# A change to a kernel

A Trainium2 kernel in raw Bass. Each change is traced through the code before it is run; then its result is given, and at the end why.

## The inputs

From the reference program:

~~~python
kernel_name = 'mk_vit_tower_postln_d2_tok_img1024_r4_68bce4'
~~~

The reference program's inputs, by name, type and shape:

~~~text
x: float32 [16, 3, 96, 96]
L0_tok_W: float32 [768, 256]
L0_tok_b: float32 [256]
L0_attn_Wq: float32 [256, 256]
L0_attn_Wk: float32 [256, 256]
L0_attn_Wv: float32 [256, 256]
L0_attn_Wo: float32 [256, 256]
L0_attn_bo: float32 [256]
L0_attn_rel_emb: float32 [32, 16]
L0_ffn_gate_w: bfloat16 [32, 256]
L0_ffn_bias: float32 [32]
L0_ffn_W1: bfloat16 [32, 256, 128]
L0_ffn_W3: bfloat16 [32, 256, 128]
L0_ffn_W2: bfloat16 [32, 128, 256]
L0_ffn_sw1: bfloat16 [128, 256]
L0_ffn_sw3: bfloat16 [128, 256]
L0_ffn_sw2: bfloat16 [256, 128]
L1_attn_w_qkv: float32 [768, 256]
L1_attn_w_out: float32 [256, 256]
L1_attn_b_out: float32 [256]
L1_ffn_phi_w: float32 [2048, 256]
L1_ffn_phi_b: float32 [2048]
L1_ffn_expert_w: float32 [64, 256, 256]
L1_ffn_expert_b: float32 [64, 256]
~~~

## The kernel

This version passes the check below. Parts that the changes do not touch are left out, as marked.

~~~python
from contextlib import ExitStack
import concourse.bass as bass
from concourse import mybir
ALU = mybir.AluOpType
ACT = mybir.ActivationFunctionType
AX = mybir.AxisListType
F32 = mybir.dt.float32
F16 = mybir.dt.float16
BF16 = mybir.dt.bfloat16
U32 = mybir.dt.uint32
I32 = mybir.dt.int32
P = 128
NIMG, SEQ = 16, 36
TOK = NIMG * SEQ
D = 256
KD = D // P
TILES = -(-TOK // P)
TPAD = TILES * P
LAST = TOK - (TILES - 1) * P
HEADS, DH = 16, 16
HH = HEADS // KD
GROUP = NIMG // 2
GT = GROUP * SEQ
SLOT = 64
PAIRS = NIMG // 2
PATCH_K = 768 // P
NEXP, TOPK, CAP = 32, 4, 256
CHUNKS = [(0, 256), (256, TOK - 256)]
SE, SP = 64, 32
NP_ = SE * SP
NPT = NP_ // P
HALF = NP_ // 2
PAIRS_OF_SLOTS = NPT // 2
EPS = 1e-5
TURNED = ((0, 2 * P), (2 * P, TPAD))
SCALE = DH ** -0.5
MOE_W = 2 * KD * P + D
MOE_CHUNK = 3
PARTS = 4
MOE_LAG = 4
PHI_AT = (3, 6, 9, 12)
BIAS_AT = 10
UNITS = 2 * (NEXP + 1)
EW_SLOTS = 32
C_SCALE = 1024.0
W_SCALE = 256.0
SPLIT = ((0, 0), (0, 1), (1, 0))
EW_DMA = 2
BUCKETS = 32
CF = {}
CB = {}
# ... lines 52 to 56 left out
CF_W = _at
# ... lines 58 to 61 left out
CB_W = _at + _at % 2
class Chain:
    def __init__(self, eng, sem):
        self.eng, self.sem, self.n = eng, sem, 0
    def mark(self, ins):
        ins.then_inc(self.sem, 1)
        self.n += 1
        return self.n
    def need(self, n):
        self.eng.wait_ge(self.sem, n)
    def link(self, ins):
        self.need(self.mark(ins))
def build(nc, a, out):
    ctx = ExitStack()
    with ctx:
        def sb(name, shape, dt=F32):
            return ctx.enter_context(nc.sbuf_tensor("sb_" + name, shape, dt))
        def sem(name):
            return ctx.enter_context(nc.semaphore(name))
        bank = [ctx.enter_context(nc.psum_tensor(f"bank{i}", [P, 512], F32)) for i in range(8)]
# ... lines 82 to 96 left out
        hT = sb("hT", [P, KD, TPAD])
        xhi = sb("xhi", [P, KD, TPAD], F16)
        xlo = sb("xlo", [P, KD, TPAD], F16)
        stats = sb("stats", [P, 8, 6])
        mv = sb("mv", [P, 8, 2])
        ln = sb("ln", [P, 5, 8])
        ew = sb("ew", [P, EW_SLOTS, KD, D])
        moe_slots = -(-(NEXP + 1) * MOE_W // (2 * KD * D))
        ew_first = EW_SLOTS - moe_slots
        moe_w = ew[:, ew_first:, :, :].rearrange("p a b c -> p (a b c)").bitcast(BF16)[:, 0:(NEXP + 1) * MOE_W]
        moe_w = moe_w.rearrange("p (e w) -> p e w", w=MOE_W)
        R1 = 24800
        r1 = sb("r1", [P, R1])
        def carve(at, *shape):
            n = 1
            for s in shape:
                n *= s
            v = r1[:, at:at + n]
            assert at + n <= R1, (at, shape)
            if len(shape) > 1:
                names = "abcdef"[:len(shape)]
                v = v.rearrange("p (" + " ".join(names) + ") -> p " + " ".join(names),
                                **{x: s for x, s in zip(names[1:], shape[1:])})
            return v
        patches = carve(0, PATCH_K, TOK)
        tokw = carve(PATCH_K * TOK, PATCH_K, D)
        BD = carve(0, 4, GROUP, HH, SEQ)
        at = 4 * GROUP * HH * SEQ
        Vbd = carve(at, NIMG, HEADS // 2, 32); at += NIMG * HEADS // 2 * 32
        xTi = carve(at, KD, NIMG, SLOT); at += KD * NIMG * SLOT
        pads = carve(at, 2, KD, NIMG, SLOT); at += 2 * KD * NIMG * SLOT
        oT = carve(at, KD, TPAD); at += KD * TPAD
        low = at
        pad1 = at - KD * TPAD - KD * NIMG * SLOT
        S0 = carve(pad1, 3, HEADS, SEQ)
        bias0 = carve(at, HEADS, SEQ); at += HEADS * SEQ
        Pb = carve(at, 2, HEADS // 2, 2, SLOT); at += 2 * HEADS * SLOT
        PT = carve(at, 2, HEADS // 2, 2, SEQ); at += 2 * HEADS * SEQ
        sm0 = carve(at, 3, 3, HEADS); at += 9 * HEADS
        at = low
        Qs = carve(at, 2, 4, GT); at += 8 * GT
        rt = carve(at, 2, 2, GT)
        E1 = carve(at, 3, 2, 2, 4, SEQ); at += 12 * 4 * SEQ
        dn1 = xhi[:, 0, 0:8 * SEQ].bitcast(F32).rearrange("p (a b) -> p a b", a=2)
        at = 0
        act_s = carve(at, 2, 320); at += 640
        act_p = carve(at, 2, 320); at += 640
        act_m = carve(at, 3, 320); at += 960
        act_r = carve(at, 2, 320); at += 640
        parts = carve(at, PARTS * 3 * 160).bitcast(BF16).rearrange("p (u j n) -> p u j n", u=PARTS, j=3)
        at += PARTS * 3 * 160
        gbc = carve(at, 3, TOK); at += 3 * TOK
        gT = carve(at, TPAD); at += TPAD
        rsc = carve(at, 8, TILES, NEXP); at += 8 * TILES * NEXP
        rmask = carve(at, TILES * NEXP // 2); at += TILES * NEXP // 2
        rmax = carve(at, TILES, 8); at += 8 * TILES
        ridx = carve(at, TILES, 8); at += 8 * TILES
        req = carve(at, TILES, NEXP, TOPK); at += TILES * NEXP * TOPK
        rsum = carve(at, 2, TILES); at += 2 * TILES
        maskb = rmask.bitcast(BF16).rearrange("p (t e) -> p t e", t=TILES)
        at = 0
        L = carve(at, TILES, NP_); at += TILES * NP_
        Eb = carve(at, 3, HALF)
        Dp = carve(at + 3 * HALF, 3 * HALF).bitcast(F16).rearrange("p (b j n) -> p b j n", b=3, j=2)
        CT = carve(at, 2 * NPT * P).bitcast(F16).rearrange("p (b j n t) -> p b j n t", b=2, j=2, n=NPT)
        at += 2 * NPT * P
        ebr = [None, carve(at, NPT // 2, D)]; at += NPT // 2 * D
        XTt = carve(at, 2, 2, KD, P); at += 4 * KD * P
        Yt = carve(at, NPT, D); at += NPT * D
        Yp = r1[:, at - NPT * D:at].bitcast(F16).rearrange("p (n j d) -> p n j d", n=NPT, j=2)
        ebr[0] = carve(at, NPT // 2, D); at += NPT // 2 * D
        smD = carve(at, 2, 2, HALF // SP); at += 4 * HALF // SP
        smC = carve(at, TILES, 3, SP); at += 3 * TILES * SP
        Xs = Yt
        AW_SLOTS, PHI_SLOTS, BIAS_SLOTS = 6, NP_ // D, NP_ // (KD * D)
        LOW = EW_SLOTS - PHI_SLOTS - BIAS_SLOTS - BIAS_SLOTS // 2
        HALF_BIAS = EW_SLOTS - PHI_SLOTS - BIAS_SLOTS // 2
        def slot_floats(e0, e1):
            return ew[:, e0:e1].rearrange("p a b c -> p (a b c)")
        phip = slot_floats(EW_SLOTS - PHI_SLOTS, EW_SLOTS).bitcast(F16).rearrange("p (j k n) -> p j k n", j=2, k=KD)
        phib = slot_floats(LOW, HALF_BIAS)
        phib3 = slot_floats(HALF_BIAS, EW_SLOTS - PHI_SLOTS).bitcast(BF16)
        phi_slots = phi[:, :, :].rearrange("p k n -> p (k n)").rearrange("p (s k h) -> p s k h", k=KD, h=D)
        hp = hT[:, :, :].rearrange("p k n -> p (k n)").bitcast(F16).rearrange("p (t j d) -> p t j d", t=TILES, j=2)
        FIRST = LOW + PHI_SLOTS + AW_SLOTS
        AGAIN = FIRST + EW_SLOTS - LOW
        def expert_at(e, n=1):
            if e < LOW:
                return ew[:, e:e + n]
            if e < LOW + PHI_SLOTS:
                return phi_slots[:, e - LOW:e - LOW + n]
            if e < FIRST:
                return aw[:, e - LOW - PHI_SLOTS:e - LOW - PHI_SLOTS + n]
            if e < AGAIN:
                return ew[:, e - FIRST + LOW:e - FIRST + LOW + n]
            return ew[:, e - AGAIN:e - AGAIN + n]
        gT_dram = nc.dram_tensor("gT_scratch", [NEXP, TOK], F32, kind="Internal").ap()
        S = {}
        def s(name):
            if name not in S:
                S[name] = sem(name)
            return S[name]
        for n in ("ld_bo1 ld_const ld_attn0 ld_attn1 ld_phi ld_phib ld_gate ld_out "
                  "dve_chain").split():
            s(n)
        ld_moe = [sem(f"ld_moe{i}") for i in range(-(-(NEXP + 1) // MOE_CHUNK))]
        ld_ew = [sem(f"ld_ew{i}") for i in range(EW_SLOTS // EW_DMA)]
        ld_patch = [sem(f"ld_patch{i}") for i in range(PATCH_K)]
        ld_g = [sem(f"ld_g{i}") for i in range(3)]
        ld_eb = [sem(f"ld_eb{i}") for i in range(2)]
        for n in ("hT_mm hT_sb h_tr h_res xTi_ok zero_ok bias_mm bias_ok relp_ok "
                  "q_mm q_sb k_mm kbd_ok kbd_act v_mm v_sb_a v_sb_d sc_mm sc_free mx_ok sub_ok exp_ok rs_ok p_ok "
                  "tr_mm pt_ok av_mm oT_ok wo_mm r_ok var_ok std_ok ln_ok lnT_mm lnT_sb "
                  "route_mm route_sc mask_ok pos_mm g_ok gT_mm gT_sb g_st ab_mm silu_ok p1_ok m_ok hi_ok rest_ok "
                  "mid_ok parts_ok w2_used "
                  "qk_mm qk_act rope_ok x1i q1a_ok q1d_ok q1p_ok v1_mm v1_a v1_d s1_mm e1_ok e1m_ok av1_mm o1_ok "
                  "wo1_mm pC l_mm l_sb mD sD eD rD nD xt_mm xt_sb mC sC eC rC nC xln xtan xtT_mm xtT_sb yh_ok yl_ok ct_lo "
                  "phi_hi phi_lo phib_ok dh_ok dl_ok hh_ok hl_ok spare_ok "
                  "yt_mm yt_sb ct_mm ct_sb y_mm y_sb fin_ok hT_zero xhi_ok").split():
            s(n)
        block = ctx.enter_context(nc.Block())
        def tiles(t):
            return P if t < TILES - 1 else LAST
        def rows(b, t):
            return bank[b + t // 2][:, (t % 2) * D:(t % 2 + 1) * D]
        def piece(g, dh):
            return dh * 2 + g
        @block.sync
        def _(sp):
# ... lines 226 to 257 left out
            def load_experts(e0, e1):
                for e in range(e0, e1, EW_DMA):
                    i = e // EW_DMA
                    if i >= len(ld_ew):
                        sp.wait_ge(ld_ew[i % len(ld_ew)], 16)
                    sp.dma_start(expert_at(e, EW_DMA).rearrange("p n k h -> p (n k) h"),
                                 ewd[:, e:e + EW_DMA].rearrange("p n k h -> p (n k) h")).then_inc(ld_ew[i % len(ld_ew)], 16)
            def slot_bias(hf):
                for j in range(4):
                    sp.dma_start(ebr[hf][32 * j:32 * j + 32].rearrange("p n d -> p (n d)"),
                                 a["expert_b"][j, hf * NPT // 2 * D:(hf + 1) * NPT // 2 * D]
                                 .partition_broadcast(32)).then_inc(ld_eb[hf], 16)
            sp.dma_start(phib[0:96, :], a["phi_b"].partition_broadcast(96)).then_inc(s("ld_phib"), 16)
            load_experts(0, LOW)
            sp.wait_ge(s("phi_lo"), 4)
            load_experts(LOW, LOW + PHI_SLOTS)
            sp.wait_ge(s("wo1_mm"), TILES)
            load_experts(LOW + PHI_SLOTS, FIRST)
            slot_bias(0)
            sp.wait_ge(s("l_mm"), 4 * TILES)
# ... lines 278 to 291 left out
        def _(pe):
            mm = nc.tensor.matmul
            def proj(b, w, g, dh, src=hT):
                for k in range(KD):
                    m = mm(bank[b][:, 0:GT], aw[:, w, k, dh * P:(dh + 1) * P], src[:, k, g * GT:(g + 1) * GT],
                           start=(k == 0), stop=(k == KD - 1))
                return m
            def values(w, b, signal, first=0):
                for j in range(2):
                    for k in range(KD):
                        m = mm(bank[first + b][:, j * D:(j + 1) * D],
                               xTi[:, k, 4 * b + 2 * j:4 * b + 2 * j + 2, :].rearrange("p i t -> p (i t)"),
                               aw[:, w, k, :], start=(k == 0), stop=(k == KD - 1), skip_group_check=True)
                m.then_inc(s(signal), 1)
            def out_proj(w, signal):
                for t in range(TILES):
                    for k in range(KD):
                        m = mm(rows(0, t), oT[:, k, t * P:(t + 1) * P], aw[:, w, k, :],
                               start=(k == 0), stop=(k == KD - 1), skip_group_check=True)
                    m.then_inc(s(signal), 1)
            def turn(base):
                for t in range(TILES):
                    pe.wait_ge(s("ln_ok"), base + t + 1)
                    for dh in range(KD):
                        to = bank[3 + dh][:, t * P:(t + 1) * P] if t < 2 else bank[5 + dh][:, (t - 2) * P:(t - 1) * P]
                        m = nc.tensor.transpose(to, h[:, t, dh * P:(dh + 1) * P], ident)
                    if t in (1, TILES - 1):
                        m.then_inc(s("lnT_mm"), 1)
            for k in range(PATCH_K):
                pe.wait_ge(ld_patch[k], 32)
                for dh in range(KD):
                    for g in range(2):
                        m = mm(bank[piece(g, dh)][:, 0:GT], tokw[:, k, dh * P:(dh + 1) * P],
                               patches[:, k, g * GT:(g + 1) * GT], start=(k == 0), stop=(k == PATCH_K - 1))
                        if k == PATCH_K - 1:
                            m.then_inc(s("hT_mm"), 1)
# ... lines 328 to 374 left out
            def turn0(i):
                pe.wait_ge(s("p_ok"), i + 1)
                if i == 0:
                    pe.wait_ge(s("v_sb_a"), 4)
                    pe.wait_ge(s("v_sb_d"), 4)
                if i >= 1:
                    pe.wait_ge(s("pt_ok"), i)
                for hp in range(HEADS // 2):
                    m = nc.tensor.transpose(bank[4 + hp // 4][:, (hp % 4) * P:(hp % 4 + 1) * P],
                                            Pb[:, i % 2, hp].rearrange("p a b -> p (a b)"), ident)
                m.then_inc(s("tr_mm"), 1)
            def apply0(i):
                pe.wait_ge(s("pt_ok"), i + 1)
                if i >= 2:
                    pe.wait_ge(s("oT_ok"), i - 1)
                for im in range(2):
                    for hp in range(HEADS // 2):
                        m = mm(bank[6 + i % 2][32 * (hp % 4):32 * (hp % 4) + 32,
                                              (hp // 4) * 2 * SEQ + im * SEQ:(hp // 4) * 2 * SEQ + (im + 1) * SEQ],
                               Vbd[:, 2 * i + im, hp, :], PT[:, i % 2, hp, im, :],
                               start=True, stop=True, skip_group_check=True)
                m.then_inc(s("av_mm"), 1)
            for i in range(PAIRS + 3):
                if i < PAIRS:
                    scores0(i)
                if i == 1:
                    pe.wait_ge(s("xTi_ok"), 2)
                    for b in range(4):
                        pe.wait_ge(s("kbd_ok"), 1 + b % 2)
                        if b >= 2:
                            pe.wait_ge(s("kbd_act"), b - 1)
                        values(2, b, "v_mm", 4)
                if 2 <= i < PAIRS + 2:
                    turn0(i - 2)
# ... lines 409 to 424 left out
            def queue_places():
                pe.wait_ge(s("mask_ok"), 1)
                for t in range(TILES):
                    for j in range(t + 1):
                        m = mm(bank[7][:, t * NEXP:(t + 1) * NEXP], cbv["before" if j == t else "ones"],
                               maskb[:, j, :], start=(j == 0), stop=(j == t), skip_group_check=True)
                m.then_inc(s("pos_mm"), 1)
            def turn_gates():
                pe.wait_ge(s("g_ok"), 1)
                for t in range(TILES):
                    b, o = (7, t * P) if t < 4 else (0, 0)
                    m = nc.tensor.transpose(bank[b][0:NEXP, o:o + P], rsc[:, 5, t, :], ident)
                m.then_inc(s("gT_mm"), 1)
# ... lines 438 to 440 left out
                pe.wait_ge(ld_moe[e // MOE_CHUNK], 16)
                if u >= 2:
                    pe.wait_ge(s("p1_ok"), u - 1)
                for b in range(2):
                    j = 0
                    for part in (xhi, xlo):
                        for k in range(KD):
                            o = (b * KD + k) * P
                            m = mm(bank[3 + 2 * (u % 2) + b][:, 0:n], moe_w[:, e, o:o + P], part[:, k, t0:t0 + n],
                                   start=(j == 0), stop=(j == 3))
                            j += 1
                m.then_inc(s("ab_mm"), 1)
            def down(u):
                e, ch = u // 2, u % 2
                t0, n = CHUNKS[ch]
                pe.wait_ge(s("parts_ok"), u + 1)
                if u == 0:
                    pe.wait_ge(s("gT_sb"), 2)
                for t in range(t0 // P, -(-(t0 + n) // P)):
                    k = tiles(t)
                    for j in range(3):
                        m = mm(rows(0, t)[0:k], parts[:, u % PARTS, j, t * P - t0:t * P - t0 + k],
                               moe_w[:, e, 2 * KD * P:MOE_W], start=(e == 0 and t % 2 == 0 and j == 0),
                               stop=(e == NEXP and j == 2), skip_group_check=True)
                m.then_inc(s("w2_used"), 1)
            for u in range(UNITS + MOE_LAG):
                if u < UNITS:
                    up(u)
                if u == 1:
                    queue_places()
                    turn_gates()
                if u >= MOE_LAG:
                    down(u - MOE_LAG)
            turn(TILES)
            pe.wait_ge(s("lnT_sb"), 8)
            pe.wait_ge(s("ld_attn1"), 64)
            for n in range(8):
                g, dh = n % 2, (n // 2) % 2
                proj(n, n // 4, g, dh).then_inc(s("qk_mm"), 1)
            pe.wait_ge(s("x1i"), 2)
            for b in range(4):
                pe.wait_ge(s("qk_act"), b + 1)
                values(2, b, "v1_mm")
            def scores1(st):
                u, j = st // 4, st % 4
                g, dh = u // 2, u % 2
                if st == 0:
                    pe.wait_ge(s("rope_ok"), 8)
                    pe.wait_ge(s("qk_act"), 8)
                    pe.wait_ge(s("v1_a"), 4)
                    pe.wait_ge(s("v1_d"), 4)
                if j == 0:
                    pe.wait_ge(s("q1a_ok" if u < 2 else "q1d_ok"), u % 2 + 1)
                    pe.wait_ge(s("q1p_ok"), u + 1)
                if st >= 2:
                    pe.wait_ge(s("e1_ok"), st - 1)
                for kind in range(2):
                    bd = BD[:, 2 * (u % 2) + kind]
                    for im in range(2):
                        for par in range(2):
                            img = 2 * j + im
                            m = mm(bank[2 * (st % 2) + kind][64 * par:64 * par + 64, im * 144:(im + 1) * 144],
                                   pads[:, kind, dh, g * GROUP + img, :],
                                   bd[:, img].rearrange("p (a b) c -> p a b c", b=2)[:, :, par, :],
                                   start=True, stop=True, skip_group_check=True)
                m.then_inc(s("s1_mm"), 1)
            def apply1(st):
                u, j = st // 4, st % 4
                g, dh = u // 2, u % 2
                pe.wait_ge(s("e1m_ok"), st + 1)
                if st >= 2:
                    pe.wait_ge(s("o1_ok"), st - 1)
                for hp in range(4):
                    to = bank[4 + 2 * (st % 2)][32 * hp:32 * hp + 32, :]
                    for im in range(2):
                        mm(to[:, im * SEQ:(im + 1) * SEQ], Vbd[:, g * GROUP + 2 * j + im, dh * 4 + hp, :],
                           E1[:, st % 3, 0, im, hp, :], start=True, stop=True, skip_group_check=True)
                    m = mm(bank[5 + 2 * (st % 2)][32 * hp:32 * hp + 32, 0:2 * SEQ], c["ones32"],
                           E1[:, st % 3, 1, :, hp, :], start=True, stop=True, skip_group_check=True)
                m.then_inc(s("av1_mm"), 1)
            for st in range(18):
                if st < 16:
                    scores1(st)
                if st >= 2:
                    apply1(st - 2)
            pe.wait_ge(s("o1_ok"), 16)
            pe.wait_ge(s("e1_ok"), 16)
            out_proj(3, "wo1_mm")
            turn(2 * TILES)
            pe.wait_ge(s("lnT_sb"), 12)
            pe.wait_ge(s("phi_lo"), 4)
            pe.wait_ge(s("phib_ok"), 1)
            def logits(u):
                hf, t = u // TILES, u % TILES
                for q in range(2):
                    n = 2 * u + q
                    if n >= 4:
                        pe.wait_ge(s("l_sb"), n - 3)
                    o = hf * HALF + q * 512
                    mm(bank[n % 4][:, :], cbv["ones"][0:96], phib3[0:96, o:o + 512], start=True, stop=False)
                    for k in range(KD):
                        for i, j in SPLIT:
                            m = mm(bank[n % 4][:, :], (xhi, xlo)[i][:, k, t * P:(t + 1) * P],
                                   phip[:, j, k, o:o + 512], start=False, stop=(k == KD - 1 and i == 1))
                    m.then_inc(s("l_mm"), 1)
            def gather(u):
                hf, t = u // TILES, u % TILES
                pe.wait_ge(s("dl_ok"), u + 1)
                if u == 0:
                    pe.wait_ge(s("hl_ok"), 1)
                if u == TILES:
# ... lines 552 to 560 left out
            def slots_in(m):
                pe.wait_ge(s("xtan"), 2 * m + 2)
                if m >= 2:
                    pe.wait_ge(s("xtT_sb"), m - 1)
                for i in range(2):
                    for k in range(KD):
                        o = (i * KD + k) * P
                        x = nc.tensor.transpose(bank[m % 2][:, o:o + P], Xs[:, 2 * m + i, k * P:(k + 1) * P], ident)
                x.then_inc(s("xtT_mm"), 1)
# ... lines 570 to 583 left out
            def turn_weights(t):
                if t == 0:
                    pe.wait_ge(s("xt_sb"), 8)
                pe.wait_ge(s("nC"), t + 1)
                for b in range(4):
                    if t >= 1:
                        pe.wait_ge(s("ct_lo"), 4 * (t - 1) + b + 1)
                    for q in range(4):
                        n = 4 * b + q
                        m = nc.tensor.transpose(bank[4 + b][:, q * P:(q + 1) * P], L[:, t, n * P:(n + 1) * P], ident)
                    m.then_inc(s("ct_mm"), 1)
# ... lines 595 to 630 left out
        def _(act):
            A = nc.scalar.activation
            def scaled_copies(to, src):
                for hd in range(HH):
                    m = A(to[:, :, hd, :], src, ACT.Copy, scale=c["head"][:, hd:hd + 1])
                return m
            def values_evac(b, im, signal, first=0):
                v = bank[first + b][64 * im:64 * im + 64, :].rearrange("p (j h a d) -> p j h a d", j=2, a=2, d=DH)
                for par in range(2):
                    to = Vbd[64 * par:64 * par + 64, 4 * b:4 * b + 4].rearrange("p (j i) h d -> p j i h d", i=2)
                    m = A(to[:, :, im, :, DH * par:DH * par + DH], v[:, :, :, par, :], ACT.Copy)
                m.then_inc(s(signal), 1)
            roots = [0]
            def std(t0, t1):
                roots[0] += 1
                act.wait_ge(s("var_ok"), roots[0])
                A(ln[:, 1, t0:t1], ln[:, 0, t0:t1], ACT.Sqrt).then_inc(s("std_ok"), 1)
            def high_rows(n):
                for i, (c0, c1) in enumerate(TURNED):
                    act.wait_ge(s("lnT_mm"), 2 * n - 1 + i)
                    for dh in range(KD):
                        A(xhi[:, dh, c0:c1], bank[3 + 2 * i + dh][:, 0:c1 - c0], ACT.Copy).then_inc(s("xhi_ok"), 1)
            def warm(f):
                A(spare[:, 1:2], spare[:, 0:1], f)
            act.wait_ge(s("spare_ok"), 1)
            act.wait_ge(s("ld_const"), 96)
            for i in range(4):
                dh, g = i // 2, i % 2
                act.wait_ge(s("hT_mm"), i + 1)
                A(hT[:, dh, g * GT:(g + 1) * GT], bank[i][:, 0:GT], ACT.Identity,
                  bias=tokb[:, dh:dh + 1]).then_inc(s("hT_sb"), 1)
            for i in range(4):
# ... lines 663 to 666 left out
                A(pads[:, 0, dh, g * GROUP:(g + 1) * GROUP, 0:SEQ],
                  bank[i][:, 0:GT].rearrange("p (i t) -> p i t", i=GROUP), ACT.Copy, scale=SCALE).then_inc(s("q_sb"), 1)
            for g in range(2):
                act.wait_ge(s("k_mm"), 2 * g + 2)
                scaled_copies(BD[:, piece(g, 1)], bank[4 + piece(g, 1)][:, 0:GT].rearrange("p (i t) -> p i t", i=GROUP))\
                    .then_inc(s("kbd_act"), 1)
            for b in range(4):
                act.wait_ge(s("v_mm"), b + 1)
                values_evac(b, 0, "v_sb_a", 4)
            def evac_pt(i):
                act.wait_ge(s("tr_mm"), i + 1)
                if i >= 2:
                    act.wait_ge(s("av_mm"), i - 1)
                for b in range(2):
                    m = A(PT[:, i % 2, 4 * b:4 * b + 4],
                          bank[4 + b][:, :].rearrange("p (h i q) -> p h i q", h=4, i=2)[:, :, :, 0:SEQ], ACT.Copy)
                m.then_inc(s("pt_ok"), 1)
# ... lines 684 to 696 left out
            def unit(u):
                return u % 2, CHUNKS[u % 2][1]
            def silu(u):
                act.wait_ge(s("ab_mm"), u + 1)
                if u >= 2:
                    act.wait_ge(s("p1_ok"), u - 1)
                A(act_s[:, u % 2, 0:unit(u)[1]], bank[3 + 2 * (u % 2)][:, 0:unit(u)[1]], ACT.Silu)\
                    .then_inc(s("silu_ok"), 1)
            def high(u):
                act.wait_ge(s("m_ok"), u + 1)
                if u >= PARTS:
                    act.wait_ge(s("w2_used"), u - PARTS + 1)
                n = unit(u)[1]
                A(parts[:, u % PARTS, 0, 0:n], act_m[:, u % 3, 0:n], ACT.Copy).then_inc(s("hi_ok"), 1)
            def middle(u):
                act.wait_ge(s("rest_ok"), u + 1)
                n = unit(u)[1]
                A(parts[:, u % PARTS, 1, 0:n], act_r[:, u % 2, 0:n], ACT.Copy).then_inc(s("mid_ok"), 1)
            for u in range(UNITS + 2):
                if u < UNITS:
                    silu(u)
                if u == 1:
                    act.wait_ge(s("gT_mm"), 1)
                    A(gT[0:NEXP, 0:4 * P], bank[7][0:NEXP, :], ACT.Copy).then_inc(s("gT_sb"), 1)
                    A(gT[0:NEXP, 4 * P:TPAD], bank[0][0:NEXP, 0:P], ACT.Copy).then_inc(s("gT_sb"), 1)
                if 1 <= u <= UNITS:
                    high(u - 1)
                if u >= 2:
                    middle(u - 2)
            std(0, 2)
            std(2, 5)
            warm(ACT.Exp)
            for i, (c0, c1) in enumerate(TURNED):
                act.wait_ge(s("lnT_mm"), 3 + i)
                A(hT[:, 0, c0:c1], bank[3 + 2 * i][:, 0:c1 - c0], ACT.Copy).then_inc(s("lnT_sb"), 1)
            def plain1(u):
                src = Qs[:, 1, u, :].rearrange("p (i t) -> p i t", i=GROUP)
                scaled_copies(BD[:, 2 * u + 1], src).then_inc(s("q1a_ok"), 1)
            for n in range(8):
                g, dh = n % 2, (n // 2) % 2
                act.wait_ge(s("qk_mm"), n + 1)
                src = bank[n][:, 0:GT]
                if n < 4:
                    A(Qs[:, 1, 2 * g + dh, :], src, ACT.Copy).then_inc(s("qk_act"), 1)
                else:
                    if n == 4:
                        act.wait_ge(s("qk_act"), 4)
                        plain1(0)
                        act.wait_ge(s("zero_ok"), 6)
                    A(pads[:, 1, dh, g * GROUP:(g + 1) * GROUP, 0:SEQ], src.rearrange("p (i t) -> p i t", i=GROUP),
                      ACT.Copy).then_inc(s("qk_act"), 1)
            for j in range(4):
                act.wait_ge(s("v1_mm"), j + 1)
                values_evac(j, 0, "v1_a")
            plain1(1)
            for st in range(16):
                if st in PHI_AT:
                    q = PHI_AT.index(st)
                    if q == 0:
                        act.wait_ge(s("ld_phi"), 32)
                    o = slice(q % 2 * HALF, (q % 2 + 1) * HALF)
                    A(phip[:, 0, q // 2, o], phi[:, q // 2, o], ACT.Copy, scale=W_SCALE).then_inc(s("phi_hi"), 1)
                act.wait_ge(s("s1_mm"), st + 1)
                if st >= 3:
                    act.wait_ge(s("av1_mm"), st - 2)
                for kind in range(2):
                    m = A(E1[:, st % 3, kind].rearrange("p a b c -> p (a b c)"),
                          bank[2 * (st % 2) + kind][:, 0:288], ACT.Exp, scale=SCALE)
                m.then_inc(s("e1_ok"), 1)
            std(0, 2)
            std(2, 5)
            warm(ACT.Exp)
            high_rows(3)
            A(hp[:, :, 0, :], h[:, :, :], ACT.Copy).then_inc(s("hh_ok"), 1)
            def exp_c(t):
                act.wait_ge(s("sC"), t + 1)
                A(L[:, t, :], L[:, t, :], ACT.Exp).then_inc(s("eC"), 1)
            def slots_tanh(n):
                if n % 8 == 0:
                    act.wait_ge(s("xln"), n // 8 + 1)
                i = n % 8
                A(Xs[:, n, :], Xs[:, n, :], ACT.Tanh, bias=ln[:, 4, i:i + 1], scale=ln[:, 2, i:i + 1])\
                    .then_inc(s("xtan"), 1)
            def slots_turned(m):
                act.wait_ge(s("xtT_mm"), m + 1)
                if m >= 2:
                    act.wait_ge(s("yt_mm"), m - 1)
                A(XTt[:, m % 2].rearrange("p i a b -> p (i a b)"), bank[m % 2][:, :], ACT.Copy)\
                    .then_inc(s("xtT_sb"), 1)
            def slots_high(q):
                act.wait_ge(s("yt_sb"), 2 * q + 2)
                n = slice(4 * (q % 2), 4 * (q % 2) + 4)
                A(Yp[:, 4 * q:4 * q + 4, 0, :], ebr[q // 2][:, n, :], ACT.Copy).then_inc(s("yh_ok"), 1)
            def weights_turned(t):
                for b in range(4):
                    act.wait_ge(s("ct_mm"), 4 * t + b + 1)
                    if t >= 2 and b == 0:
                        act.wait_ge(s("y_mm"), t - 1)
                    A(CT[:, t % 2, 0, 4 * b:4 * b + 4].rearrange("p a b -> p (a b)"), bank[4 + b][:, :],
                      ACT.Copy, scale=C_SCALE).then_inc(s("ct_sb"), 1)
            def logits_out(u):
                hf, t = u // TILES, u % TILES
                for q in range(2):
                    o = hf * HALF + q * 512
                    act.wait_ge(s("l_mm"), 2 * u + q + 1)
                    A(L[:, t, o:o + 512], bank[(2 * u + q) % 4][:, :], ACT.Copy, scale=1.0 / W_SCALE)\
                        .then_inc(s("l_sb"), 1)
            def exp_d(u):
                act.wait_ge(s("sD"), u + 1)
                A(Eb[:, u % 3, :], Eb[:, u % 3, :], ACT.Exp).then_inc(s("eD"), 1)
            def high_d(u):
                act.wait_ge(s("nD"), u + 1)
                if u >= 3:
                    act.wait_ge(s("xt_mm"), u - 2)
                A(Dp[:, u % 3, 0, :], Eb[:, u % 3, :], ACT.Copy, scale=C_SCALE).then_inc(s("dh_ok"), 1)
# ... lines 812 to 843 left out
        def _(dve):
            V = nc.vector
            ch = Chain(dve, s("dve_chain"))
            link = ch.link
            def layernorm(signal, counts, groups, k_last):
                for b0, b1 in groups:
                    for b in range(b0, b1):
                        dve.wait_ge(s(signal), counts[b])
                        w, k = (2, P) if b < 2 else (1, k_last)
                        link(V.tensor_tensor(
                            h[0:k, 2 * b:2 * b + w, :], bank[b][0:k, 0:w * D].rearrange("p (t d) -> p t d", t=w),
                            h[0:k, 2 * b:2 * b + w, :], ALU.add))
                        for t in range(2 * b, 2 * b + w):
                            m = V.bn_stats(stats[:, t, :], h[:, t, :])
                    link(m)
                    normed(2 * b0, min(2 * b1, TILES), "ln_ok")
            roots = [0]
            def normed(t0, t1, signal):
                for t in range(t0, t1):
                    m = V.bn_aggr(mv[:, t, :], stats[:, t, :])
                link(m)
                roots[0] += 1
                V.tensor_scalar(ln[:, 0, t0:t1], mv[:, t0:t1, 1], EPS, None, ALU.add).then_inc(s("var_ok"), 1)
                dve.wait_ge(s("std_ok"), roots[0])
                link(V.reciprocal(ln[:, 2, t0:t1], ln[:, 1, t0:t1]))
                newton_step(t0, t1)
                for t in range(t0, t1):
                    V.tensor_scalar(h[:, t, :], h[:, t, :], mv[:, t, 0:1], ln[:, 2, t:t + 1], ALU.subtract,
                                    ALU.mult).then_inc(s(signal), 1)
            def turned(n):
                for i, (c0, c1) in enumerate(TURNED):
                    dve.wait_ge(s("lnT_mm"), 2 * n - 1 + i)
                    V.tensor_copy(hT[:, 1, c0:c1], bank[4 + 2 * i][:, 0:c1 - c0]).then_inc(s("lnT_sb"), 1)
            high_count = [0]
            def low_rows():
                for i, (c0, c1) in enumerate(TURNED):
                    for dh in range(KD):
                        high_count[0] += 1
                        dve.wait_ge(s("xhi_ok"), high_count[0])
                        V.tensor_tensor(xlo[:, dh, c0:c1], bank[3 + 2 * i + dh][:, 0:c1 - c0], xhi[:, dh, c0:c1],
                                        ALU.subtract).then_inc(s("lnT_sb"), 1)
            def newton_step(t0, t1):
                v, y, x = ln[:, 0, t0:t1], ln[:, 2, t0:t1], ln[:, 3, t0:t1]
                link(V.tensor_tensor(x, y, y, ALU.mult))
                link(V.scalar_tensor_tensor(x, x, -0.5, v, ALU.mult, ALU.mult))
                link(V.scalar_tensor_tensor(y, x, 1.5, y, ALU.add, ALU.mult))
            def values_evac(b, im, signal, first=0):
                v = bank[first + b][64 * im:64 * im + 64, :].rearrange("p (j h a d) -> p j h a d", j=2, a=2, d=DH)
                for par in range(2):
                    to = Vbd[64 * par:64 * par + 64, 4 * b:4 * b + 4].rearrange("p (j i) h d -> p j i h d", i=2)
                    m = V.tensor_copy(to[:, :, im, :, DH * par:DH * par + DH], v[:, :, :, par, :])
                m.then_inc(s(signal), 1)
            def expand(to, src):
                return V.tensor_tensor(to, src.unsqueeze(2).broadcast_to([P, GROUP, HH, SEQ]),
                                       c["head"].unsqueeze(1).unsqueeze(3).broadcast_to([P, GROUP, HH, SEQ]),
                                       ALU.mult)
# ... lines 900 to 924 left out
            for g in range(2):
                dve.wait_ge(s("k_mm"), 2 * g + 1)
                expand(BD[:, piece(g, 0)], bank[4 + piece(g, 0)][:, 0:GT].rearrange("p (i t) -> p i t", i=GROUP))\
                    .then_inc(s("kbd_ok"), 1)
            def add0(i):
                dve.wait_ge(s("sc_mm"), i + 1)
                if i >= 3:
                    dve.wait_ge(s("p_ok"), i - 2)
                for dh in range(KD):
                    m = V.tensor_tensor(S0[:, i % 3, 8 * dh:8 * dh + 8, :],
                                        bank[2 * (i % 2) + dh][:, 0:288].rearrange("p (h k) -> p h k", h=8),
                                        bias0[:, 8 * dh:8 * dh + 8, :], ALU.add)
                m.then_inc(s("sc_free"), 1)
                dve.wait_ge(s("sc_free"), i + 1)
                V.tensor_reduce(sm0[:, i % 3, 0, :], S0[:, i % 3], AX.X, ALU.max).then_inc(s("mx_ok"), 1)
            def sum0(i):
                dve.wait_ge(s("exp_ok"), i + 1)
                link(V.tensor_reduce(sm0[:, i % 3, 1, :], S0[:, i % 3], AX.X, ALU.add))
                V.reciprocal(sm0[:, i % 3, 2, :], sm0[:, i % 3, 1, :]).then_inc(s("rs_ok"), 1)
            def out0(i):
                dve.wait_ge(s("av_mm"), i + 1)
                V.tensor_copy(oT[:, :, 2 * i * SEQ:2 * (i + 1) * SEQ],
                              bank[6 + i % 2][:, 0:4 * SEQ].rearrange("p (a b) -> p a b", a=KD)).then_inc(s("oT_ok"), 1)
            for i in range(PAIRS + 4):
                if i < PAIRS:
                    add0(i)
                if i == 1:
                    dve.wait_ge(s("zero_ok"), 4)
                    for b in range(4):
                        dve.wait_ge(s("v_mm"), b + 1)
                        values_evac(b, 1, "v_sb_d", 4)
                if 1 <= i <= PAIRS:
                    sum0(i - 1)
# ... lines 958 to 985 left out
            def product(u):
                n = CHUNKS[u % 2][1]
                dve.wait_ge(s("silu_ok"), u + 1)
                if u >= 2:
                    dve.wait_ge(s("m_ok"), u - 1)
                V.tensor_tensor(act_p[:, u % 2, 0:n], bank[4 + 2 * (u % 2)][:, 0:n], act_s[:, u % 2, 0:n],
                                ALU.mult).then_inc(s("p1_ok"), 1)
            def rest(u):
                n = CHUNKS[u % 2][1]
                dve.wait_ge(s("hi_ok"), u + 1)
                V.tensor_tensor(act_r[:, u % 2, 0:n], act_m[:, u % 3, 0:n], parts[:, u % PARTS, 0, 0:n],
                                ALU.subtract).then_inc(s("rest_ok"), 1)
            def low_part(u):
                n = CHUNKS[u % 2][1]
                dve.wait_ge(s("mid_ok"), u + 1)
                V.tensor_tensor(parts[:, u % PARTS, 2, 0:n], act_r[:, u % 2, 0:n], parts[:, u % PARTS, 1, 0:n],
                                ALU.subtract).then_inc(s("parts_ok"), 1)
            for u in range(UNITS + 2):
                if u < UNITS:
                    product(u)
                if u >= 2:
                    low_part(u - 2)
                if 1 <= u <= UNITS:
                    rest(u - 1)
            layernorm("w2_used", (UNITS - 1, UNITS, UNITS), ((0, 1), (1, 3)), LAST)
            turned(2)
            swap = [i ^ 1 for i in range(32)]
            def by_image(v):
                return v.rearrange("p (i t) -> p i t", i=GROUP)
            for n in range(8):
                g, dh = n % 2, (n // 2) % 2
                dve.wait_ge(s("qk_act"), n + 1)
                if n < 4:
                    src, to = by_image(Qs[:, 1, 2 * g + dh, :]), by_image(Qs[:, 0, 2 * g + dh, :])
                else:
                    src, to = (pads[:, kind, dh, g * GROUP:(g + 1) * GROUP, 0:SEQ] for kind in (1, 0))
                if n == 4:
                    dve.wait_ge(s("zero_ok"), 6)
                swapped, turned_x = by_image(rt[:, n % 2, 0]), by_image(rt[:, n % 2, 1])
                V.tensor_tensor(turned_x, src, c["cos"].unsqueeze(1).broadcast_to([P, GROUP, SEQ]), ALU.mult)
                link(V.stream_shuffle(swapped, src, swap))
                link(V.tensor_tensor(swapped, swapped, c["sin"].unsqueeze(1).broadcast_to([P, GROUP, SEQ]), ALU.mult))
                V.tensor_tensor(to, turned_x, swapped, ALU.add).then_inc(s("rope_ok"), 1)
            dve.wait_ge(s("zero_ok"), 6)
            for j in range(4):
                dve.wait_ge(s("v1_mm"), j + 1)
                values_evac(j, 1, "v1_d")
            def plain1(u):
                dve.wait_ge(s("s1_mm"), 4 * (u - 1))
                expand(BD[:, 2 * (u % 2) + 1], Qs[:, 1, u, :].rearrange("p (i t) -> p i t", i=GROUP))\
                    .then_inc(s("q1d_ok"), 1)
            def out1(st):
                u, j = st // 4, st % 4
                g, dh = u // 2, u % 2
                dve.wait_ge(s("av1_mm"), st + 1)
                link(V.reciprocal(dn1[:, st % 2, :], bank[5 + 2 * (st % 2)][:, 0:2 * SEQ]))
                o = (g * GROUP + 2 * j) * SEQ
                V.tensor_tensor(oT[:, dh, o:o + 2 * SEQ], bank[4 + 2 * (st % 2)][:, 0:2 * SEQ], dn1[:, st % 2, :],
                                ALU.mult).then_inc(s("o1_ok"), 1)
            for st in range(17):
                if st >= 1:
                    out1(st - 1)
                if st - 1 in PHI_AT:
                    q = PHI_AT.index(st - 1)
                    dve.wait_ge(s("phi_hi"), q + 1)
                    o = slice(q % 2 * HALF, (q % 2 + 1) * HALF)
                    V.scalar_tensor_tensor(phip[:, 1, q // 2, o], phi[:, q // 2, o], W_SCALE, phip[:, 0, q // 2, o],
                                           ALU.mult, ALU.subtract).then_inc(s("phi_lo"), 1)
                if st == BIAS_AT:
                    dve.wait_ge(s("ld_phib"), 16)
                    link(V.tensor_scalar(phib[0:96, :], phib[0:96, :], W_SCALE / 32, None, ALU.mult))
                    link(V.tensor_copy(phib3[0:96, :], phib[0:96, :]))
                    link(V.tensor_tensor(phib[0:96, :], phib[0:96, :], phib3[0:96, :], ALU.subtract))
                if st == BIAS_AT + 2:
                    link(V.tensor_copy(phib3[32:64, :], phib[32:64, :]))
                    link(V.tensor_copy(phib3[64:96, :], phib[64:96, :]))
                    link(V.tensor_tensor(phib[64:96, :], phib[64:96, :], phib3[64:96, :], ALU.subtract))
                    V.tensor_copy(phib3[64:96, :], phib[64:96, :]).then_inc(s("phib_ok"), 1)
                if st in (4, 8):
                    plain1(st // 4 + 1)
            dve.wait_ge(s("ld_bo1"), 16)
            for t in range(TILES):
                m = V.tensor_tensor(h[:, t, :], h[:, t, :], attn_b[:, :], ALU.add)
            link(m)
            layernorm("wo1_mm", (2, 4, 5), ((0, 1), (1, 3)), P)
            low_rows()
            def max_c(t, hf):
                V.tensor_reduce(smC[:, t, 2 * hf, :],
                                L[:, t, hf * HALF:(hf + 1) * HALF].rearrange("p (n s) -> p s n", s=SP), AX.X,
                                ALU.max).then_inc(s("pC"), 1)
                if hf:
                    dve.wait_ge(s("pC"), TILES + t + 1)
                    V.tensor_tensor(smC[:, t, 0, :], smC[:, t, 0, :], smC[:, t, 2, :], ALU.max).then_inc(s("mC"), 1)
            def sum_c(t):
                dve.wait_ge(s("eC"), t + 1)
                link(V.tensor_reduce(smC[:, t, 1, :], L[:, t, :].rearrange("p (n s) -> p s n", s=SP), AX.X,
                                     ALU.add))
                return ch.mark(V.reciprocal(smC[:, t, 1, :], smC[:, t, 1, :]))
            def norm_c(t, summed):
                ch.need(summed)
                V.tensor_tensor(L[:, t, :].rearrange("p (n s) -> p n s", s=SP),
                                L[:, t, :].rearrange("p (n s) -> p n s", s=SP),
                                smC[:, t, 1, :].unsqueeze(1).broadcast_to([P, SE, SP]),
                                ALU.mult).then_inc(s("nC"), 1)
            def max_d(u):
                hf, t = u // TILES, u % TILES
                dve.wait_ge(s("l_sb"), 2 * u + 2)
                V.tensor_reduce(smD[:, u % 2, 0, :],
                                L[:, t, hf * HALF:(hf + 1) * HALF].rearrange("p (n s) -> p n s", s=SP), AX.X,
                                ALU.max).then_inc(s("mD"), 1)
            def sum_d(u):
                dve.wait_ge(s("eD"), u + 1)
                if u >= 2:
                    dve.wait_ge(s("nD"), u - 1)
                link(V.tensor_reduce(smD[:, u % 2, 1, :], Eb[:, u % 3].rearrange("p (n s) -> p n s", s=SP), AX.X,
                                     ALU.add))
                V.reciprocal(smD[:, u % 2, 1, :], smD[:, u % 2, 1, :]).then_inc(s("rD"), 1)
            def low_d(u):
                dve.wait_ge(s("dh_ok"), u + 1)
                V.scalar_tensor_tensor(Dp[:, u % 3, 1, :], Eb[:, u % 3, :], C_SCALE, Dp[:, u % 3, 0, :], ALU.mult,
                                       ALU.subtract).then_inc(s("dl_ok"), 1)
            def slots_clip(hf):
                dve.wait_ge(s("xt_mm"), TILES * (hf + 1))
                for b in range(4):
                    V.tensor_scalar(Xs[:, 8 * hf + 2 * b:8 * hf + 2 * b + 2, :],
                                    bank[4 + b][:, :].rearrange("p (n d) -> p n d", n=2), -33000.0 * C_SCALE, 65000.0 * C_SCALE,
                                    ALU.max, ALU.min).then_inc(s("xt_sb"), 1)
            def slots_stats(n0, n1):
                dve.wait_ge(s("xt_sb"), 4 * (n0 // 8 + 1))
                for n in range(n0, n1):
                    m = V.bn_stats(stats[:, n % 8, :], Xs[:, n, :])
                return ch.mark(m)
            def slots_variance(hf, last):
                ch.need(last)
                for n in range(8):
                    m = V.bn_aggr(mv[:, n, :], stats[:, n, :])
                link(m)
                link(V.tensor_scalar(ln[:, 0, 0:8], mv[:, 0:8, 1], EPS * C_SCALE ** 2, None, ALU.add))
            def slots_norm(hf):
                guess = ln[:, 2, 0:8].bitcast(I32)
                link(V.tensor_scalar(guess, ln[:, 0, 0:8].bitcast(I32), 1, None, ALU.logical_shift_right))
                link(V.tensor_scalar(guess, guess, -1, 0x5F3759DF, ALU.mult, ALU.add))
                for _ in range(3):
                    newton_step(0, 8)
                V.scalar_tensor_tensor(ln[:, 4, 0:8], mv[:, 0:8, 0], -1.0, ln[:, 2, 0:8], ALU.mult, ALU.mult)\
                    .then_inc(s("xln"), 1)
            def slots_out(m):
                hf = m // 4
                dve.wait_ge(s("yt_mm"), m + 1)
                if m % 4 == 0:
                    dve.wait_ge(ld_eb[hf], 64)
                b = ebr[hf][:, 2 * (m % 4):2 * (m % 4) + 2, :].rearrange("p n d -> p (n d)")
                V.tensor_tensor(b, bank[2 + m % 2][:, :], b, ALU.add).then_inc(s("yt_sb"), 1)
# ... lines 1139 to 1153 left out
            def weights_low(t):
                for b in range(4):
                    dve.wait_ge(s("ct_sb"), 4 * t + b + 1)
                    n = slice(4 * b, 4 * b + 4)
                    V.scalar_tensor_tensor(CT[:, t % 2, 1, n].rearrange("p a b -> p (a b)"), bank[4 + b][:, :],
                                           C_SCALE, CT[:, t % 2, 0, n].rearrange("p a b -> p (a b)"), ALU.mult,
                                           ALU.subtract).then_inc(s("ct_lo"), 1)
# ... lines 1161 to 1196 left out
        def _(pool):
            G = nc.gpsimd
# ... lines 1199 to 1208 left out
            def bcast(v):
                return v.unsqueeze(2).broadcast_to([P, HEADS, SEQ])
            def norm0(i):
                pool.wait_ge(s("rs_ok"), i + 1)
                if i >= 2:
                    pool.wait_ge(s("tr_mm"), i - 1)
                G.tensor_tensor(Pb[:, i % 2].rearrange("p a b c -> p (a b) c")[:, :, 0:SEQ], S0[:, i % 3],
                                bcast(sm0[:, i % 3, 2, :]), ALU.mult).then_inc(s("p_ok"), 1)
# ... lines 1217 to 1242 left out
            def rotated1(u):
                if u >= 2:
                    pool.wait_ge(s("s1_mm"), 4 * (u - 1))
                pool.wait_ge(s("rope_ok"), (1, 3, 2, 4)[u])
                src = Qs[:, 0, u, :].rearrange("p (i t) -> p i t", i=GROUP)
                G.tensor_tensor(BD[:, 2 * (u % 2)], src.unsqueeze(2).broadcast_to([P, GROUP, HH, SEQ]),
                                c["head"].unsqueeze(1).unsqueeze(3).broadcast_to([P, GROUP, HH, SEQ]),
                                ALU.mult).then_inc(s("q1p_ok"), 1)
# ... lines 1251 to 1259 left out
            def by_expert(v):
                return v.rearrange("p (n s) -> p n s", s=SP)
            def sub_d(u):
                hf, t = u // TILES, u % TILES
                pool.wait_ge(s("mD"), u + 1)
                if u >= 3:
                    pool.wait_ge(s("dl_ok"), u - 2)
                G.tensor_tensor(by_expert(Eb[:, u % 3]), by_expert(L[:, t, hf * HALF:(hf + 1) * HALF]),
                                smD[:, u % 2, 0, :].unsqueeze(2).broadcast_to([P, HALF // SP, SP]),
                                ALU.subtract).then_inc(s("sD"), 1)
            def norm_d(u):
                pool.wait_ge(s("rD"), u + 1)
                G.tensor_tensor(by_expert(Eb[:, u % 3]), by_expert(Eb[:, u % 3]),
                                smD[:, u % 2, 1, :].unsqueeze(2).broadcast_to([P, HALF // SP, SP]),
                                ALU.mult).then_inc(s("nD"), 1)
            def sub_c(t):
                pool.wait_ge(s("mC"), t + 1)
                pool.wait_ge(s("sD"), TILES + t + 1)
                G.tensor_tensor(by_expert(L[:, t, :]), by_expert(L[:, t, :]),
                                smC[:, t, 0, :].unsqueeze(1).broadcast_to([P, SE, SP]),
                                ALU.subtract).then_inc(s("sC"), 1)
# ... lines 1281 to 1287 left out
            def slots_low(q):
                pool.wait_ge(s("yh_ok"), q + 1)
                n = slice(4 * (q % 2), 4 * (q % 2) + 4)
                G.tensor_tensor(Yp[:, 4 * q:4 * q + 4, 1, :], ebr[q // 2][:, n, :], Yp[:, 4 * q:4 * q + 4, 0, :],
                                ALU.subtract).then_inc(s("yl_ok"), 1)
# ... lines 1293 to 1296 left out
def vit_tower(nc, *args):
    build(nc, dict(zip(NAMES, args[:-1])), args[-1])
NAMES = ["patches", "tok_w", "tok_b", "wq0", "wk0", "wv0", "wo0", "bo0", "rel_emb", "gate_w", "route_b", "moe_w",
# ... lines 1300 to 1303 left out
    def f(n):
        return cf[:, CF[n][0]:CF[n][0] + CF[n][1]]
    def b(n):
        return cb[:, CB[n][0]:CB[n][0] + CB[n][1]]
# ... lines 1308 to 1331 left out
def kernel(**inputs):
# ... lines 1333 to 1339 left out
    def expert(w1, w3, w2):
        n = w1.shape[0]
        up = [w.reshape(n, KD, P, P).transpose(0, 2, 1, 3).reshape(n, P, KD * P) for w in (w1, w3)]
        return _np.concatenate(up + [w2], axis=2)
# ... lines 1344 to 1364 left out
    for name in NAMES:
        v = _np.ascontiguousarray(host[name])
        arrays[f"in_{name}_dram"] = v
        args.append(nc.dram_tensor(f"in_{name}_dram", v.shape, _mybir.dt.from_np(v.dtype), kind="ExternalInput").ap())
    out = nc.dram_tensor("out_0_dram", (TOK, D), _mybir.dt.float32, kind="ExternalOutput").ap()
# ... lines 1370 to 1373 left out
~~~

## The check

Each version is built for the chip and then run in the instruction-level simulator with its race detector on. The run must end, and the outputs must be finite and agree with the reference within bounds. A version can fail by a data race, a semaphore race, a deadlock, NaN or inf, wrong values, a read of memory that it has not written, or a refusal by the build. The simulator fills memory that was never written with NaN and refuses most reads of bytes that still belong to an earlier tile.

## Change 1, to the kernel above

~~~diff
--- before.py
+++ after.py
@@ -135,7 +135,6 @@
         sm0 = carve(at, 3, 3, HEADS); at += 9 * HEADS
         at = low
         Qs = carve(at, 2, 4, GT); at += 8 * GT
-        rt = carve(at, 2, 2, GT)
         E1 = carve(at, 3, 2, 2, 4, SEQ); at += 12 * 4 * SEQ
         dn1 = xhi[:, 0, 0:8 * SEQ].bitcast(F32).rearrange("p (a b) -> p a b", a=2)
         at = 0
@@ -176,6 +175,7 @@
         phip = slot_floats(EW_SLOTS - PHI_SLOTS, EW_SLOTS).bitcast(F16).rearrange("p (j k n) -> p j k n", j=2, k=KD)
         phib = slot_floats(LOW, HALF_BIAS)
         phib3 = slot_floats(HALF_BIAS, EW_SLOTS - PHI_SLOTS).bitcast(BF16)
+        rt = slot_floats(EW_SLOTS - PHI_SLOTS, EW_SLOTS)[:, 0:4 * GT].rearrange("p (b i n) -> p b i n", b=2, i=2)
         phi_slots = phi[:, :, :].rearrange("p k n -> p (k n)").rearrange("p (s k h) -> p s k h", k=KD, h=D)
         hp = hT[:, :, :].rearrange("p k n -> p (k n)").bitcast(F16).rearrange("p (t j d) -> p t j d", t=TILES, j=2)
         FIRST = LOW + PHI_SLOTS + AW_SLOTS
@@ -479,17 +479,14 @@
                 proj(n, n // 4, g, dh).then_inc(s("qk_mm"), 1)
             pe.wait_ge(s("x1i"), 2)
             for b in range(4):
-                pe.wait_ge(s("qk_act"), b + 1)
-                values(2, b, "v1_mm")
+                pe.wait_ge(s("qk_act"), 4 + b + 1)
+                values(2, b, "v1_mm", 4)
             def scores1(st):
                 u, j = st // 4, st % 4
                 g, dh = u // 2, u % 2
-                if st == 0:
-                    pe.wait_ge(s("rope_ok"), 8)
-                    pe.wait_ge(s("qk_act"), 8)
-                    pe.wait_ge(s("v1_a"), 4)
-                    pe.wait_ge(s("v1_d"), 4)
                 if j == 0:
+                    pe.wait_ge(s("rope_ok"), 4 + 2 * dh + g + 1)
+                    pe.wait_ge(s("qk_act"), 4 + 2 * dh + g + 1)
                     pe.wait_ge(s("q1a_ok" if u < 2 else "q1d_ok"), u % 2 + 1)
                     pe.wait_ge(s("q1p_ok"), u + 1)
                 if st >= 2:
@@ -507,6 +504,9 @@
             def apply1(st):
                 u, j = st // 4, st % 4
                 g, dh = u // 2, u % 2
+                if st == 0:
+                    pe.wait_ge(s("v1_a"), 4)
+                    pe.wait_ge(s("v1_d"), 4)
                 pe.wait_ge(s("e1m_ok"), st + 1)
                 if st >= 2:
                     pe.wait_ge(s("o1_ok"), st - 1)
@@ -747,13 +747,14 @@
                       ACT.Copy).then_inc(s("qk_act"), 1)
             for j in range(4):
                 act.wait_ge(s("v1_mm"), j + 1)
-                values_evac(j, 0, "v1_a")
+                values_evac(j, 0, "v1_a", 4)
             plain1(1)
             for st in range(16):
                 if st in PHI_AT:
                     q = PHI_AT.index(st)
                     if q == 0:
                         act.wait_ge(s("ld_phi"), 32)
+                        act.wait_ge(s("rope_ok"), 8)
                     o = slice(q % 2 * HALF, (q % 2 + 1) * HALF)
                     A(phip[:, 0, q // 2, o], phi[:, q // 2, o], ACT.Copy, scale=W_SCALE).then_inc(s("phi_hi"), 1)
                 act.wait_ge(s("s1_mm"), st + 1)
@@ -1029,7 +1030,7 @@
             dve.wait_ge(s("zero_ok"), 6)
             for j in range(4):
                 dve.wait_ge(s("v1_mm"), j + 1)
-                values_evac(j, 1, "v1_d")
+                values_evac(j, 1, "v1_d", 4)
             def plain1(u):
                 dve.wait_ge(s("s1_mm"), 4 * (u - 1))
                 expand(BD[:, 2 * (u % 2) + 1], Qs[:, 1, u, :].rearrange("p (i t) -> p i t", i=GROUP))\
~~~

### Trace

1. Hunks in order.
- `rt` leaves r1. Its old carve had no `at +=`, so E1 sat at the same place.
- `rt` becomes the first `4 * GT` floats of ew slots 24 and up.
- `values` for block 1 moves from banks 0..3 to 4..7, and its wait goes from `qk_act` b+1 to 5+b.
- `scores1` drops its st == 0 waits (`rope_ok` 8, `qk_act` 8, `v1_a` 4, `v1_d` 4). It gains, at j == 0, waits on `rope_ok` and `qk_act` for 4+2*dh+g+1.
- `apply1(0)` gains `v1_a` 4 and `v1_d` 4.
- ACT `values_evac` reads banks 4..7, and ACT waits `rope_ok` 8 before the first phip write.
- DVE `values_evac` reads banks 4..7.

2. r1 addresses. BD is 4*8*8*36 = 9216 floats, Vbd 4096 (to 13312), xTi 2048 (15360), pads 4096 (19456), oT 1280 (20736 = low). Qs takes 2304, to 23040. E1 takes 12*4*36 = 1728, from 23040 to 24768, below R1 = 24800. Since the removed line never advanced `at`, E1 does not move. Formerly rt (1152 floats from 23040) lay under E1, which explains the old `rope_ok` 8 before any score.

3. The new rt. A slot is KD*D = 512 floats. PHI_SLOTS = 8, BIAS_SLOTS = 4, LOW = 18, HALF_BIAS = 22, so phib is slots 18..21, phib3 22..23, phip 24..31. `rt` is 4*288 = 1152 floats, slots 24, 25 and part of 26. The view factors as 2 x 2 x 288, and `slot_floats` is defined above it. It is F32 SBUF from partition 0, legal for `tensor_tensor` and `stream_shuffle`; each half is written before it is read within an iteration.

4. Does rt land on live expert weights? MOE_W = 768, 33*768 bf16 need 25 slots, so moe_w starts at slot 7 and covers slot 24: rt falls on experts 22 to 25. Their readers are PE matmuls in `up` and `down`. Before rope, DVE runs `layernorm("w2_used", (UNITS - 1, UNITS, UNITS), ...)`, so all 66 `down` calls have completed, and all `up` calls precede the last `down`; the Trainium skill states that matmuls start and complete in program order. The DMAs that filled moe_w were waited on by PE through `ld_moe`. The overlap is closed.

5. Does anything write slots 24..26 during rope? `load_experts(0, LOW)` fills slots 0..17, the next eight go to phi, the next six to aw. Experts reach ew slots again from FIRST = 32, past the `l_mm` wait; phib is slots 18..21. The remaining candidate is phip. With j = 0, k = 0..1 it covers 4096 f16 = floats 0..2047 of the region, so ACT's `phi_hi` writes overwrite rt. The first is at st = 3, behind `act.wait_ge(s("rope_ok"), 8)`. The eighth increment sits on the last add that reads rt, and the earlier rt users on DVE's FIFO queue are behind links or earlier adds. The `phi_lo` writes go to j = 1, floats 2048 and up, away from rt. Later q = 1, 2, 3 follow in ACT order. Closed.

6. Slot reuse of rt: n%2 alternates. At n = 2 the multiply overwrites `turned_x` of n = 0, whose add was issued before the two linked instructions of n = 1. Those waits see completions of later DVE instructions, on a FIFO engine. Within an iteration, the `turned_x` multiply lies before two links, and the final add comes after them.

7. PSUM for values. proj n writes bank n; only ACT reads it, with `qk_act` n+1. `values(2, b, "v1_mm", 4)` writes bank 4+b after `qk_act` 5+b: b = 0 needs 5 (bank 4 evacuated), b = 2 needs 7 (bank 6), b = 3 needs 8 (bank 7). Exact. Two column groups share the bank, each with `start` on k = 0; the first is finished before the second begins, so the cleared bits harm nothing. ACT reads partitions 0..63 and DVE 64..127: different quadrants, which the Trainium skill's bank-by-quadrant collision rule permits. Both now use first = 4, as the producer does.

8. Who last held banks 0..3 when `scores1(0)` writes 0 and 1? proj n = 0..3, evacuated by `qk_act` 4. PE has already waited for 8 in `values`. Later scores use 2*(st%2)+kind, within 0..3, from st = 2 under the `e1_ok` wait. Values no longer touch these, so removing the v1 waits there leaves no conflict.

9. Banks 4..7 in `apply1`: st = 0 writes 4 and 5, st = 1 writes 6 and 7. The evacuations read all four. `apply1(0)` waits for `v1_a` 4 and `v1_d` 4 before its first matmul, and that also covers its Vbd reads. From st = 2, `o1_ok` st-1 governs reuse.

10. Is the per-unit rope count right? n = 4+2*dh+g holds key piece (g, dh), so `rope_ok` n+1. u = 0 (g0, dh0) waits 5; u = 1 (g0, dh1) waits 7; u = 2 (g1, dh0) waits 6, already met; u = 3 waits 8. PE reads `pads[:, kind, dh, g * GROUP + img, :]`: kind 0 from DVE rope and kind 1 from ACT. The padding zeros were ordered by `zero_ok` 6 ahead of both writers. DVE writing other (g, dh) pieces meanwhile touches disjoint bytes. BD halves still have `q1a_ok`/`q1d_ok` and `q1p_ok`. Each counter here has one incrementing engine, in order.

11. E1 while rope still runs. ACT may write E1 at st = 0 with `rope_ok` at 5. Rope then touches pads, Qs and rt; Qs ends at 23040 where E1 begins, and rt is in ew. There is no shared byte. E1 is reused only after `av1_mm` st-2.

12. Deadlock. ACT's eight evacuations need qk_mm, zero_ok and its own qk_act, not DVE rope. PE values need `qk_act` 8. DVE finishes rope on `qk_act` and zero_ok, then v1_d on v1_mm. PE issues scores 0 and 1, then scores 2 after `e1_ok` 1, then apply 0 on v1_d; none depends backwards. ACT's `rope_ok` 8 at st = 3 waits only on DVE work before out1. At u = 2, `q1d_ok` comes after out1(3), reached by apply1(3) at PE's st = 5, before scores1(8). The left-out Pool lines hold `e1m_ok`; no changed line alters what they produce, and they are not guessed at.

13. Weighing: no fault was found. The riskiest access is rt inside phip and moe_w space, closed below by the `w2_used` UNITS wait and above by `act.wait_ge(s("rope_ok"), 8)`. Next is the earlier E1 write, which is safe because the alias is gone. The residual risk is in left-out Pool and sync lines. The expectation is a pass.

Verdict before the run: it passes the check (chance of passing: 92 in 100).

### Result

The version passed the check.

## Why change 1 passed

A near version failed with a data race:

~~~text
RaceCondition: Single-core race (core 0)
WRITE(sb_r1) without proper synchronization with prior op READ(sb_r1) which is DVE instruction #380, but this WRITE is only synchronized with DVE instructions through #372.
Prior Instruction I-5159 : DVE TensorTensor wait:S[dve_chain]>=68 out=[dt.float32@sb_r1_set+16384:[[24800, 128], [64, 8], [1, 36]]] in=[dt.float32@sb_r1_set+23328:[[24800, 128], [1, 288]], dt.float32@sb_r1_set+23040:[[24800, 128], [1, 288]]] op=AluOpType.add  update:S[rope_ok]++1
[cut]
~~~

From that version to this one:

~~~diff
--- before.py
+++ after.py
@@ -136,5 +136,4 @@
         at = low
         Qs = carve(at, 2, 4, GT); at += 8 * GT
-        rt = carve(at, 2, 2, GT)
         E1 = carve(at, 3, 2, 2, 4, SEQ); at += 12 * 4 * SEQ
         dn1 = xhi[:, 0, 0:8 * SEQ].bitcast(F32).rearrange("p (a b) -> p a b", a=2)
@@ -177,4 +176,5 @@
         phib = slot_floats(LOW, HALF_BIAS)
         phib3 = slot_floats(HALF_BIAS, EW_SLOTS - PHI_SLOTS).bitcast(BF16)
+        rt = slot_floats(EW_SLOTS - PHI_SLOTS, EW_SLOTS)[:, 0:4 * GT].rearrange("p (b i n) -> p b i n", b=2, i=2)
         phi_slots = phi[:, :, :].rearrange("p k n -> p (k n)").rearrange("p (s k h) -> p s k h", k=KD, h=D)
         hp = hT[:, :, :].rearrange("p k n -> p (k n)").bitcast(F16).rearrange("p (t j d) -> p t j d", t=TILES, j=2)
@@ -755,4 +755,5 @@
                     if q == 0:
                         act.wait_ge(s("ld_phi"), 32)
+                        act.wait_ge(s("rope_ok"), 8)
                     o = slice(q % 2 * HALF, (q % 2 + 1) * HALF)
                     A(phip[:, 0, q // 2, o], phi[:, q // 2, o], ACT.Copy, scale=W_SCALE).then_inc(s("phi_hi"), 1)
~~~

The easiest break was the scratch `rt` once the unit-0 scores no longer wait for all of rope. `rt = carve(at, 2, 2, GT)` had no `at +=`, so it shared floats 23040 to 24191 of r1 with E1.

The near version kept that line. Its message names the DVE add reading 23328 and 23040, which is `rt[:, 0]`, and writing 16384, which is `pads` kind 0, dh 1, g 0: n = 6, whose add gives `rope_ok` 7. Four DVE instructions per trip put #372 at the add of n = 4, `rope_ok` 5, which is what unit 0 now waits for. The cut writer is likely ACT's first Exp into `E1[:, 0]` (23040 to 23615). The original kernel was protected by `pe.wait_ge(s("rope_ok"), 8)` at st == 0.

This version takes `rt` from ew slots 24 to 26, away from E1. There the next writer is `phip[:, 0, ...]`, held by the added `act.wait_ge(s("rope_ok"), 8)`; the earlier expert weights are finished by the `w2_used` wait of UNITS. What omitting the added wait alone would do is not run.

The deciding rule, bytes that one engine reads reused by another engine only behind a wait or a barrier covering their last reader, comes from the message and the code.

On a chip. No chip run of this version is shown, and a pass in the simulator leaves that open.

The trace in hindsight. Steps 2, 5 and 11 decided it: the old alias of `rt` and E1, the `rope_ok` 8 wait before phip, and E1 free of sharing.

Step 11 has a slip, "Rope then touches pads, Qs and rt": with `rope_ok` at 5 the remaining trips are n = 5 to 7, which take `src` and `to` from pads and never touch Qs. The conclusion stands.

The other recounted numbers hold, among them slots 24 to 26, experts 22 to 25, `qk_act` 5 to 8 and `rope_ok` 5, 7, 6, 8. Step 12 left the Pool lines for `e1m_ok` open, and step 13 the Pool and sync lines; the simulator pass settles those for the simulator.

To carry over. When a wait for all of a stage is split into per-unit waits, list every scratch buffer that stage still uses, find carves with no `at +=` that share bytes with a later buffer, and check which wait now orders each overlap, at the old address and the new one.
